# A change to a kernel

A Trainium2 kernel in raw Bass. Each change is traced through the code before it is run; then its result is given, and at the end why.

## The inputs

From the reference program:

~~~python
kernel_name = 'mk_adj_resnorm_d4_adj_r2_29c656'
~~~

The reference program's inputs, by name, type and shape:

~~~text
x: float32 [16, 512, 128]
adj: float32 [512, 512]
L0_gnn_w3_w: float32 [128, 256]
L0_gnn_w3_b: float32 [128]
L0_gnn_u3_w: float32 [128, 128]
L0_gnn_u3_b: float32 [128]
L0_gnn_w4_w: float32 [128, 256]
L0_gnn_w4_b: float32 [128]
L0_gnn_w5_w: float32 [128, 256]
L0_gnn_w5_b: float32 [128]
L0_gnn_u5_w: float32 [128, 128]
L0_gnn_u5_b: float32 [128]
L1_gnn_Theta1: float32 [640, 128]
L1_gnn_bias: float32 [128]
L2_gnn_q: float32 [128, 128]
L2_gnn_k: float32 [128, 128]
L2_gnn_v: float32 [128, 128]
L3_gnn_Ws: float32 [3, 128, 128]
L3_gnn_bias: float32 [128]
~~~

## The kernel

This version passes the check below. Parts that the changes do not touch are left out, as marked.

~~~python
from contextlib import ExitStack
import concourse.bass as bass
from concourse import mybir
F32 = mybir.dt.float32
F32R = mybir.dt.float32r
ALU = mybir.AluOpType
ACT = mybir.ActivationFunctionType
AX_X = mybir.AxisListType.X
P = 128
LANES = 4
STEPS = 5
EPS = 1e-5
STAGES = [("X0", 0)]
for step in range(STEPS):
    STAGES += [("A", 0), ("R", 0), ("U", 0), ("T", 0) if step < STEPS - 1 else ("TL", 0)]
STAGES += [("XA", 1), ("Y", 1), ("YT", 1), ("Z", 1), ("ZT", 1)]
STAGES += [("X2", 2), ("G", 2), ("S", 0), ("S", 1), ("S", 2), ("S", 3), ("O", 2), ("V", 2), ("VT", 2)]
STAGES += [("XA", 3), ("Y", 3), ("YT", 3), ("Z", 3), ("ZT3", 3)]
J = len(STAGES)
W = 3 * 0.216
NORM = [
    ("norm summed", "dve", 0.60, "summed", "bank0"),
    ("norm stats", "dve", 0.81, "stats", "summed"),
    ("norm moments", "dve", 0.37, "moments", "stats"),
    ("norm var_eps", "pool", 0.15, "var_eps", "moments"),
    ("norm neg_mean", "pool", 0.15, "neg_mean", "moments"),
    ("norm rstd", "pool", 0.96, "rstd", "var_eps"),
    ("norm shift", "pool", 0.15, "shift", "neg_mean rstd"),
    ("norm normed", "act", 1.55, "normed", "shift"),
]
NORM_SPLIT = [
    ("norm n_hi", "act", 0.52, "n_hi", "normed"),
    ("norm n_lo", "pool", 1.23, "n_lo", "n_hi"),
]
OPS = {
# ... lines 36 to 107 left out
GIVEN = {op[3]: {kind for kind in OPS for o in OPS[kind] if o[3] == op[3]}
         for ops in OPS.values() for op in ops if op[3]}
NORMS = 4
def given(signal, j):
    return sum(1 for kind, _ in STAGES[:max(j + 1, 0)] if kind in GIVEN[signal])
C_ALL = range(4)
LATE = {}
# ... lines 115 to 136 left out
LATE_FOR = {("XA hi", 1): [("adj lo", c) for c in C_ALL], ("Y t", 1): [("weights lo", 0)],
            ("XA hi", 3): [("lap lo", c) for c in C_ALL]}
LATE_FOR.update({("S masked", c): [("adjT", c)] for c in C_ALL})
DEADLINE = (0.0, 4.0, 8.0, 15.0)
START = (0.0, 4.0, 8.0, 15.0)
TURN = 240.0
HOP = {"pe": 0.28, "act": 0.20, "dve": 0.16, "pool": 0.17, "dma": 0.0}
URGENT = {}
def play(nodes, urgency, start):
    after = {key: [] for key in nodes}
    waits, at, begun = {}, {}, {}
    free = dict.fromkeys(HOP, 0.0)
    ready = {e: set() for e in HOP}
    for key, (e, _, before) in nodes.items():
        before = [b for b in before if b in nodes]
# ... lines 152 to 156 left out
    def choice(e):
        return min(((round(max(free[e], at[key]), 6), round(urgency[key], 6), e, str(key), key) for key in ready[e]),
                   default=None)
# ... lines 160 to 181 left out
    for i, ((name, engine, us, gives, needs), j) in enumerate(ops):
# ... lines 183 to 210 left out
    def parts(begun_before):
        return {(lane, 0, i) for lane in range(LANES) for i in range(n)
                if (begun[lane, b, i] - origin >= period) == begun_before}
    first = {key: nodes[key] for key in parts(False)}
    for key, (engine, us, before) in first.items():
        (name, *_), j = ops[key[2]]
        wanted = LATE_FOR.get((name, STAGES[j][1]), [])
        first[key] = (engine, us, before + wanted)
# ... lines 219 to 225 left out
    first = play(first, urgency, start)
    final = play({key: nodes[key] for key in parts(True)}, urgency, {})
    def entries(times, engine):
        order = sorted((t, key) for key, t in times.items()
                       if (LATE[key] if len(key) == 2 else nodes[key])[0] == engine)
        return [key if len(key) == 2 else (ops[key[2]][0][0], ops[key[2]][1], key[0], int(key in late_part))
                for _, key in order]
# ... lines 233 to 237 left out
    def __init__(self, j, period, begun_before):
        self.j, self.period, self.begun_before = j, period, begun_before
        self.first = isinstance(period, int) and period == begun_before
    def upto(self, signal, j):
        return self.batches(given(signal, J - 1), given(signal, j))
    def now(self, signal):
        return self.upto(signal, self.j)
    def before(self, signal):
        return self.upto(signal, self.j - 1)
    def batches(self, each, more):
        assert (self.period if isinstance(self.period, int) else 1) * each + more - self.begun_before * each >= 1
        return self.period * each + (more - self.begun_before * each)
    def row(self, k):
        return self.period * LANES + (k - self.begun_before * LANES)
def schedule(engine, groups, order, emit, emit_late=None):
    def run(entries, period):
        for entry in entries:
            if len(entry) == 2:
                emit_late(*entry)
            else:
                op, j, lane, begun_before = entry
                emit(op, *STAGES[j], lane, At(j, period, begun_before))
    first, middle, final = order
# ... lines 261 to 264 left out
def resnorm_gnn(nc, x, adj, w3_w, w3_b, u3_w, u3_b, w4_w, w4_b, w5_w, w5_b, u5_w, u5_b,
                theta, bias1, q_w, k_w, v_w, ws, bias3, out):
    B, N, D = x.shape
    assert D == P and N % P == 0 and B % LANES == 0
    C = N // P
    GROUPS = B // LANES
    order = timetable()
    SCORE = 1.0 / (8.0 * float(D) ** 0.5)
    with ExitStack() as ctx:
        def sb(name, shape, dt=F32):
            return ctx.enter_context(nc.sbuf_tensor(name, shape, dt))
        def sem(name):
            return ctx.enter_context(nc.semaphore(name))
        def lanes(name, shape, dt=F32):
            return [sb(f"{name}{k}", shape, dt) for k in range(LANES)]
        At_f = sb("At_f", [P, C, N])
        A_f = sb("A_f", [P, C, N])
# ... lines 282 to 285 left out
        adjT_hi, adjT_lo = sb("adjT_hi", [P, C, N], F32R), sb("adjT_lo", [P, C, N], F32R)
        lapT_hi, lapT_lo = sb("lapT_hi", [P, C, N], F32R), sb("lapT_lo", [P, C, N], F32R)
        W4, W34, W5, U3, U5H, QK, T0, T1, T2, VV, L0, L1, L2 = range(13)
        NW = 13
        w_hi, w_lo = sb("w_hi", [P, NW, P], F32R), sb("w_lo", [P, NW, P], F32R)
        ident = sb("ident", [P, P])
        ones = sb("ones", [P, P])
        cols = sb("cols", [P, 16])
        bias = sb("bias", [P, 4])
        BR, BZ, BV = range(3)
        neg_half = sb("neg_half", [P, C])
        eps = sb("eps", [P, C])
        zeros = sb("zeros", [P, N])
        deg = sb("deg", [P, 7, C])
        x_in = lanes("x_in", [P, C, P])
        x_nat = lanes("x_nat", [P, C, P])
        n_hi, n_lo = lanes("n_hi", [P, C, P], F32R), lanes("n_lo", [P, C, P], F32R)
        hT = lanes("hT", [P, N])
        t_hi, t_lo = lanes("t_hi", [P, N], F32R), lanes("t_lo", [P, N], F32R)
        m_hi, m_lo = lanes("m_hi", [P, N], F32R), lanes("m_lo", [P, N], F32R)
        q_hi, q_lo = lanes("q_hi", [P, N], F32R), lanes("q_lo", [P, N], F32R)
        r_buf, z_buf, v_buf = lanes("r_buf", [P, N]), lanes("z_buf", [P, N]), lanes("v_buf", [P, N])
        stats = lanes("stats", [P, C, 6])
        moments = lanes("moments", [P, C, 2])
        rstd = lanes("rstd", [P, 4, C])
        recip = lanes("recip", [P, C])
        bank0 = [ctx.enter_context(nc.psum_tensor(f"bank0_{k}", [P, N], F32)) for k in range(LANES)]
        bank1 = [ctx.enter_context(nc.psum_tensor(f"bank1_{k}", [P, N], F32)) for k in range(LANES)]
        sig = {s: [sem(f"{s}_{k}") for k in range(LANES)] for s in GIVEN}
        loaded = [sem(f"loaded_{k}") for k in range(LANES)]
        x_nat_free = [sem(f"x_nat_free_{k}") for k in range(LANES)]
        adj_loaded, w_loaded = sem("adj_loaded"), sem("w_loaded")
        bias_loaded, late_loaded = sem("bias_loaded"), sem("late_loaded")
        ident_ready, consts_ready = sem("ident_ready"), sem("consts_ready")
        w_summed, w_turned = sem("w_summed"), sem("w_turned")
        qk_copied, qk_product = sem("qk_copied"), sem("qk_product")
        w_hi_ready, w_lo_ready = sem("w_hi_ready"), sem("w_lo_ready")
        adj_turned = sem("adj_turned")
        adjT_hi_ready, adjT_lo_ready = sem("adjT_hi_ready"), sem("adjT_lo_ready")
        bias_steps = sem("bias_steps")
        adj_hi_ready, adj_lo_ready = sem("adj_hi_ready"), sem("adj_lo_ready")
        adjT_ready = sem("adjT_ready")
        late_w_steps = sem("late_w_steps")
        diag_cleared = sem("diag_cleared")
        dinv_steps, pow_ready = sem("dinv_steps"), sem("pow_ready")
        DEGREES, IS_POSITIVE, SAFE_PARTS, IS_SAFE, HAS_DINV, HAS_NEGATIVE = C, C + 1, C + 3, C + 4, C + 5, C + 6
# ... lines 332 to 338 left out
        qkT = v_buf[1]
        DEG, POSITIVE, ZERO, SAFE, POW, DINV, NEG_DINV = range(7)
        dinv_dram = nc.dram_tensor("dinv_scratch", (N,), F32, kind="Internal").ap()
        adj_rows = adj.rearrange("(c p) n -> p c n", p=P)
        x_rows = x.rearrange("b (c p) d -> b p c d", p=P)
        out_rows = out.rearrange("b (c p) d -> b p c d", p=P)
        block = ctx.enter_context(nc.Block())
        @block.sync
        def _(sp):
            for c in range(C):
                sp.dma_start(A_f[:, c, :], adj_rows[:, c, :]).then_inc(adj_loaded, 16)
            for k in range(LANES):
                sp.dma_start(x_in[k][:], x_rows[k]).then_inc(loaded[k], 16)
            sp.dma_start(late_raw[:, 0:5, :], theta.rearrange("(t f) o -> f t o", f=P)).then_inc(late_loaded, 16)
            sp.dma_start(late_raw[:, 5:8, :], ws.rearrange("k f o -> f k o")).then_inc(late_loaded, 16)
            sp.dma_start(late_raw[:, 8, :], v_w).then_inc(late_loaded, 16)
            sp.wait_ge(dinv_steps, HAS_DINV)
            sp.dma_start(dinv_dram.rearrange("(p c) -> p c", c=C), deg[:, DINV, :]).then_inc(dinv_moved, 16)
            sp.wait_ge(dinv_moved, 16)
            sp.dma_start(dinv_row[:].rearrange("q p c -> q (p c)"), dinv_dram.partition_broadcast(P)).then_inc(dinv_moved, 16)
            with sp.Fori(0, GROUPS - 1) as g:
                for k in range(LANES):
                    sp.wait_ge(sig["summed"][k], g * NORMS + 1)
                    src = x_rows[bass.ds(g * LANES + (k + LANES), 1)].rearrange("a p c d -> (a p) c d")
                    sp.dma_start(x_in[k][:], src).then_inc(loaded[k], 16)
            for k in range(LANES):
                sp.wait_ge(x_nat_free[k], 16 * GROUPS)
        @block.tensor
        def _(pe):
            def three(dst, st_hi, st_lo, mv_hi, mv_lo, start, stop, shared=False):
                pe.matmul(dst, st_hi, mv_hi, start=start, stop=False, skip_group_check=shared)
                pe.matmul(dst, st_hi, mv_lo, start=False, stop=False, skip_group_check=shared)
                return pe.matmul(dst, st_lo, mv_hi, start=False, stop=stop, skip_group_check=shared)
            pe.wait_ge(ident_ready, 1)
            pe.wait_ge(w_loaded, 16 * 7)
            for n, src in enumerate([u5_raw, q_raw, k_raw]):
                mm = pe.transpose(bank1[1][:, n * P:(n + 1) * P], src, ident[:])
            mm.then_inc(w_turned, 1)
            pe.wait_ge(w_summed, 4)
            for n, src in enumerate([w_sum[:, 0:P], w_sum[:, P:2 * P], w_sum[:, 2 * P:3 * P], u3_raw]):
                mm = pe.transpose(bank1[0][:, n * P:(n + 1) * P], src, ident[:])
            mm.then_inc(w_turned, 1)
            pe.wait_ge(qk_copied, 1)
            pe.matmul(bank1[2][:, 0:P], qkT[:, 0:P], qkT[:, P:2 * P], start=True, stop=True).then_inc(qk_product, 1)
            for c in range(C):
                for r in range(C):
                    if c == 0:
                        pe.wait_ge(adj_loaded, 16 * C)
                    mm = pe.transpose(bank0[c][:, r * P:(r + 1) * P], A_f[:, r, c * P:(c + 1) * P], ident[:])
                mm.then_inc(adj_turned, 1)
            pe.wait_ge(w_hi_ready, 3)
            pe.wait_ge(w_lo_ready, 3)
            pe.wait_ge(adjT_hi_ready, C)
            pe.wait_ge(adjT_lo_ready, C)
            def emit(op, kind, layer, k, at):
                def need(signal):
                    pe.wait_ge(sig[signal][k], at.before(signal))
                b0, b1 = bank0[k][:], bank1[k][:]
                def transposes(src):
                    for c in range(C):
                        mm = pe.transpose(bank0[k][:, c * P:(c + 1) * P], src(c), ident[:])
                    mm.then_inc(sig["bank0"][k], 1)
                def rows_hi(dst, mv_hi, mv_lo, start):
                    need("n_hi")
                    for c in range(C):
                        pe.matmul(dst, n_hi[k][:, c, :], mv_hi[:, c, :], start=start and c == 0, stop=False)
                        pe.matmul(dst, n_hi[k][:, c, :], mv_lo[:, c, :], start=False, stop=False)
                def rows_lo(dst, mv_hi):
                    need("n_lo")
                    for c in range(C):
                        mm = pe.matmul(dst, n_lo[k][:, c, :], mv_hi[:, c, :], start=False, stop=(c == C - 1))
                    mm.then_inc(sig["bank1"][k], 1)
                def weight(dst, w, mv_hi, mv_lo, start, stop, shared=False):
                    return three(dst, w_hi[:, w, :], w_lo[:, w, :], mv_hi[k][:], mv_lo[k][:], start, stop, shared)
                mix_hi, mix_lo = (adj_hi, adj_lo) if layer == 1 else (lapT_hi, lapT_lo)
                if op == "X0 turn":
                    if not at.first:
                        need("summed")
                    pe.wait_ge(loaded[k], at.batches(16, 16))
                    transposes(lambda c: x_in[k][:, c, :])
                if op == "A hi":
                    rows_hi(b1, adjT_hi, adjT_lo, True)
                if op == "A lo":
                    rows_lo(b1, adjT_hi)
                if op == "R u3":
                    need("t_hi")
                    need("t_lo")
                    weight(b0, U3, t_hi, t_lo, True, False)
                if op == "R w4":
                    need("m_hi")
                    need("m_lo")
                    weight(b0, W4, m_hi, m_lo, False, True).then_inc(sig["bank0"][k], 1)
                if op == "R w5":
                    weight(b1, W5, m_hi, m_lo, True, False)
                if op == "U w34":
                    need("r_tanh")
                    weight(b0, W34, m_hi, m_lo, False, True, shared=True).then_inc(sig["bank0"][k], 1)
                if op == "U u5":
                    need("q_hi")
                    need("q_lo")
                    weight(b1, U5H, q_hi, q_lo, False, True).then_inc(sig["bank1"][k], 1)
                if op == "T turn":
                    need("h_new")
# ... lines 442 to 451 left out
                        pe.wait_ge(lapT_lo_ready, C)
                    rows_hi(b1, mix_hi, mix_lo, True)
                if op == "XA lo":
                    rows_lo(b1, mix_hi)
                if op == "Y t":
                    if at.first:
                        pe.wait_ge(w_hi_ready, 4)
                        pe.wait_ge(w_lo_ready, 4)
                    need("t_hi")
                    need("t_lo")
                    weight(b0, T1 if layer == 1 else L1, t_hi, t_lo, True, False)
                if op == "Y m":
                    need("m_hi")
                    need("m_lo")
                    weight(b0, T2 if layer == 1 else L2, m_hi, m_lo, False, True).then_inc(sig["bank0"][k], 1)
                if op in ("Y turn", "Z turn", "V turn"):
                    need("hT_copied")
# ... lines 469 to 477 left out
                if op == "G qk":
                    need("t_hi")
                    need("t_lo")
                    weight(b1, QK, t_hi, t_lo, True, True).then_inc(sig["bank1"][k], 1)
                if op == "S scores":
                    if layer == 0:
# ... lines 484 to 488 left out
                if op == "S sum hi":
                    pe.wait_ge(sig["m_hi"][k], at.now("m_hi"))
                    if layer == 0:
                        need("n_hi")
# ... lines 493 to 495 left out
                if op == "S sum lo":
                    pe.wait_ge(sig["m_lo"][k], at.now("m_lo"))
                    pe.matmul(b1, n_hi[k][:, layer, :], m_lo[k][:], start=False, stop=(layer == C - 1))\
                        .then_inc(sig["bank1"][k], 1)
                if op == "O sums":
                    need("e_sum")
                    for r in range(C):
                        mm = pe.matmul(bank0[k][:, 2 * r:2 * r + 2], v_buf[k][:, r * P:(r + 1) * P],
                                       ones[:, 0:2], start=True, stop=True)
                    mm.then_inc(sig["bank0"][k], 1)
                if op == "V v":
                    need("m_hi")
                    need("m_lo")
                    weight(b1, VV, m_hi, m_lo, True, True).then_inc(sig["bank1"][k], 1)
            schedule(pe, GROUPS, order["pe"], emit)
        @block.scalar
        def _(act):
            for dst, src in [(w4_raw, w4_w), (w3_raw, w3_w), (w5_raw, w5_w), (u3_raw, u3_w), (u5_raw, u5_w),
                             (q_raw, q_w), (k_raw, k_w)]:
                act.dma_start(dst, src).then_inc(w_loaded, 16)
            for n, b in enumerate([w3_b, w4_b, w5_b, u3_b, u5_b, bias1, bias3]):
                act.dma_start(cols[:, n:n + 1], b.rearrange("(p a) -> p a", a=1)).then_inc(bias_loaded, 16)
            act.wait_ge(w_turned, 1)
            act.activation(qkT[:, 0:2 * P], bank1[1][:, P:3 * P], ACT.Copy).then_inc(qk_copied, 1)
            act.activation(w_hi[:, U5H, :], bank1[1][:, 0:P], ACT.Copy, scale=0.25).then_inc(w_hi_ready, 1)
            act.wait_ge(w_turned, 2)
            act.activation(w_hi[:, W4:U3 + 1, :], bank1[0][:].rearrange("p (w o) -> p w o", o=P), ACT.Copy, scale=0.5)\
                .then_inc(w_hi_ready, 1)
            act.wait_ge(qk_product, 1)
            act.activation(w_hi[:, QK, :], bank1[2][:, 0:P], ACT.Copy).then_inc(w_hi_ready, 1)
            for c in range(C):
                act.wait_ge(adj_turned, c + 1)
                act.activation(adjT_hi[:, c, :], bank0[c][:], ACT.Copy).then_inc(adjT_hi_ready, 1)
            act.wait_ge(bias_steps, 5)
            def late(what, c):
                if what == "adj hi":
                    act.activation(adj_hi[:, c, :], A_f[:, c, :], ACT.Copy).then_inc(adj_hi_ready, 1)
                if what == "weights hi":
                    act.wait_ge(late_w_steps, 8)
                    act.activation(w_hi[:, T0:L2 + 1, :], late_w[:], ACT.Copy).then_inc(w_hi_ready, 1)
                if what == "lap hi":
                    act.wait_ge(lap_ready, c + 1)
                    act.wait_ge(dinv_steps, HAS_NEGATIVE)
                    act.activation(lapT_hi[:, c, :], A_f[:, c, :], ACT.Copy, scale=deg[:, NEG_DINV, c:c + 1])\
                        .then_inc(lapT_hi_ready, 1)
            def emit(op, kind, layer, k, at):
                def wait(signal):
                    act.wait_ge(sig[signal][k], at.now(signal))
                def copy(signal, dst, src):
                    act.activation(dst, src, ACT.Copy).then_inc(sig[signal][k], 1)
                b0, b1 = bank0[k][:], bank1[k][:]
                if op == "X0 n_hi":
                    act.wait_ge(loaded[k], at.batches(16, 16))
                    act.activation(n_hi[k][:], x_in[k][:], ACT.Copy, scale=2.0).then_inc(sig["n_hi"][k], 1)
                if op == "X0 t_hi":
                    wait("bank0")
                    act.activation(t_hi[k][:], b0, ACT.Copy, scale=2.0).then_inc(sig["t_hi"][k], 1)
                if op == "X0 hT":
                    wait("bank0")
                    act.activation(hT[k][:], b0, ACT.Copy, scale=2.0).then_inc(sig["hT_copied"][k], 1)
                if op == "A m_hi":
                    wait("bank1")
                    copy("m_hi", m_hi[k][:], b1)
                if op == "R r_tanh":
                    wait("bank0")
                    act.activation(r_buf[k][:], b0, ACT.Tanh, bias=bias[:, BR:BR + 1], scale=0.5)\
                        .then_inc(sig["r_tanh"][k], 1)
                if op == "R q_hi":
                    wait("rh")
                    copy("q_hi", q_hi[k][:], r_buf[k][:])
                if op == "U z_tanh":
# ... lines 567 to 569 left out
                if op == "U v_tanh":
                    wait("bank1")
                    act.activation(v_buf[k][:], b1, ACT.Tanh, bias=bias[:, BV:BV + 1]).then_inc(sig["v_tanh"][k], 1)
                if op == "T n_hi":
                    wait("bank0")
                    copy("n_hi", n_hi[k][:], b0)
                if op == "T t_hi":
                    wait("h_new")
                    copy("t_hi", t_hi[k][:], hT[k][:])
                if op == "norm normed":
                    wait("shift")
                    for c in range(C):
                        mm = act.activation(x_nat[k][:, c, :], x_nat[k][:, c, :], ACT.Identity,
                                            bias=rstd[k][:, 3, c:c + 1], scale=rstd[k][:, 2, c:c + 1])
                    mm.then_inc(sig["normed"][k], 1)
                if op == "norm n_hi":
                    wait("normed")
                    copy("n_hi", n_hi[k][:], x_nat[k][:])
                if op == "ZT store":
                    wait("normed")
                    dst = out_rows[bass.ds(at.row(k), 1)].rearrange("a p c d -> (a p) c d")
                    act.dma_start(dst, x_nat[k][:]).then_inc(x_nat_free[k], 16)
                if op == "X t_hi":
                    wait("bank0")
# ... lines 594 to 614 left out
                if op == "S r_tanh":
                    if layer > 0:
                        act.wait_ge(sig["e_sum"][k], at.before("e_sum"))
                    wait("bank0")
                    act.activation(r_buf[k][:], b0, ACT.Tanh, scale=SCORE).then_inc(sig["r_tanh"][k], 1)
                if op == "S s_exp":
                    wait("r_tanh")
                    act.activation(r_buf[k][:], r_buf[k][:], ACT.Exp, scale=8.0).then_inc(sig["s_exp"][k], 1)
                if op == "O m_hi":
                    wait("bank1")
# ... lines 625 to 630 left out
        def _(dve):
            dve.memset(ones[:], 1.0).then_inc(consts_ready, 1)
            dve.memset(eps[:], EPS).then_inc(consts_ready, 1)
            dve.memset(neg_half[:], -0.5).then_inc(consts_ready, 1)
            dve.memset(zeros[:], 0.0).then_inc(consts_ready, 1)
            dve.wait_ge(w_loaded, 16 * 7)
            dve.tensor_tensor(w_sum[:, 0:P], w4_raw[:, 0:P], w4_raw[:, P:2 * P], ALU.add).then_inc(w_summed, 1)
            dve.tensor_tensor(w_sum[:, 3 * P:4 * P], w3_raw[:, 0:P], w3_raw[:, P:2 * P], ALU.add)\
                .then_inc(w_summed, 1)
            dve.tensor_tensor(w_sum[:, 2 * P:3 * P], w5_raw[:, 0:P], w5_raw[:, P:2 * P], ALU.add)\
                .then_inc(w_summed, 1)
            dve.wait_ge(w_summed, 3)
            dve.tensor_tensor(w_sum[:, P:2 * P], w_sum[:, 3 * P:4 * P], w_sum[:, 0:P], ALU.subtract)\
                .then_inc(w_summed, 1)
            dve.wait_ge(bias_loaded, 16 * 7)
            dve.tensor_tensor(cols[:, 9:10], cols[:, 1:2], cols[:, 3:4], ALU.add).then_inc(bias_steps, 1)
            dve.tensor_tensor(cols[:, 10:11], cols[:, 0:1], cols[:, 3:4], ALU.add).then_inc(bias_steps, 1)
            dve.tensor_tensor(bias[:, BV:BV + 1], cols[:, 2:3], cols[:, 4:5], ALU.add).then_inc(bias_steps, 1)
            dve.wait_ge(bias_steps, 2)
            dve.tensor_scalar(bias[:, BR:BR + 1], cols[:, 9:10], 0.5, None, ALU.mult).then_inc(bias_steps, 1)
            dve.tensor_scalar(bias[:, BZ:BZ + 1], cols[:, 10:11], 0.5, None, ALU.mult).then_inc(bias_steps, 1)
            dve.wait_ge(w_hi_ready, 2)
            dve.scalar_tensor_tensor(w_lo[:, U5H, :], bank1[1][:, 0:P], 0.25, w_hi[:, U5H, :].bitcast(F32),
                                     ALU.mult, ALU.subtract).then_inc(w_lo_ready, 1)
            dve.scalar_tensor_tensor(w_lo[:, W4:U3 + 1, :], bank1[0][:].rearrange("p (w o) -> p w o", o=P), 0.5,
                                     w_hi[:, W4:U3 + 1, :].bitcast(F32), ALU.mult, ALU.subtract)\
                .then_inc(w_lo_ready, 1)
            dve.wait_ge(w_hi_ready, 3)
            dve.tensor_tensor(w_lo[:, QK, :], bank1[2][:, 0:P], w_hi[:, QK, :].bitcast(F32), ALU.subtract)\
                .then_inc(w_lo_ready, 1)
            for c in range(C):
                dve.wait_ge(adjT_hi_ready, c + 1)
                dve.tensor_tensor(adjT_lo[:, c, :], bank0[c][:], adjT_hi[:, c, :].bitcast(F32), ALU.subtract)\
                    .then_inc(adjT_lo_ready, 1)
            def late(what, c):
                if what == "weights lo":
                    dve.wait_ge(w_hi_ready, 4)
                    dve.tensor_tensor(w_lo[:, T0:L2 + 1, :], late_w[:], w_hi[:, T0:L2 + 1, :].bitcast(F32),
                                      ALU.subtract).then_inc(w_lo_ready, 1)
                if what == "degree":
                    dve.wait_ge(diag_cleared, c + 1)
                    dve.tensor_reduce(deg[:, DEG, c:c + 1], A_f[:, c, :], AX_X, ALU.add).then_inc(dinv_steps, 1)
                if what == "positive":
                    dve.wait_ge(dinv_steps, DEGREES)
                    dve.tensor_scalar(deg[:, POSITIVE, :], deg[:, DEG, :], 0.0, None, ALU.is_gt)\
                        .then_inc(dinv_steps, 1)
                if what == "safe a":
                    dve.wait_ge(dinv_steps, IS_POSITIVE)
                    dve.tensor_scalar(deg[:, ZERO, :], deg[:, POSITIVE, :], -1.0, 1.0, ALU.mult, ALU.add)\
                        .then_inc(dinv_steps, 1)
                    dve.scalar_tensor_tensor(deg[:, SAFE, :], deg[:, DEG, :], 0.0, deg[:, POSITIVE, :],
                                             ALU.max, ALU.mult).then_inc(dinv_steps, 1)
                if what == "safe b":
                    dve.wait_ge(dinv_steps, SAFE_PARTS)
                    dve.tensor_tensor(deg[:, SAFE, :], deg[:, SAFE, :], deg[:, ZERO, :], ALU.add)\
                        .then_inc(dinv_steps, 1)
                if what == "dinv":
                    dve.wait_ge(pow_ready, 1)
                    dve.tensor_tensor(deg[:, DINV, :], deg[:, POW, :], deg[:, POSITIVE, :], ALU.mult)\
                        .then_inc(dinv_steps, 1)
                if what == "negative":
                    dve.wait_ge(dinv_steps, HAS_DINV)
                    dve.tensor_scalar(deg[:, NEG_DINV, :], deg[:, DINV, :], -1.0, None, ALU.mult)\
                        .then_inc(dinv_steps, 1)
                if what == "lap lo":
                    dve.wait_ge(lapT_hi_ready, c + 1)
                    dve.scalar_tensor_tensor(lapT_lo[:, c, :], A_f[:, c, :], deg[:, NEG_DINV, c:c + 1],
                                             lapT_hi[:, c, :].bitcast(F32), ALU.mult, ALU.subtract)\
                        .then_inc(lapT_lo_ready, 1)
            def emit(op, kind, layer, k, at):
                def wait(signal):
                    dve.wait_ge(sig[signal][k], at.now(signal))
                def low(signal, dst, src, hi):
                    dve.tensor_tensor(dst, src, hi.bitcast(F32), ALU.subtract).then_inc(sig[signal][k], 1)
# ... lines 705 to 739 left out
                if op == "norm summed":
                    if kind == "TL" and not at.first:
                        dve.wait_ge(x_nat_free[k], at.batches(16, 0))
                    wait("bank0")
                    if kind == "VT":
# ... lines 745 to 751 left out
                    else:
                        mm = dve.tensor_tensor(x_nat[k][:], b0.rearrange("p (c d) -> p c d", c=C), x_nat[k][:], ALU.add)
                    mm.then_inc(sig["summed"][k], 1)
                if op == "norm stats":
                    wait("summed")
                    for c in range(C):
                        mm = dve.bn_stats(stats[k][:, c, :], x_nat[k][:, c, :])
                    mm.then_inc(sig["stats"][k], 1)
                if op == "norm moments":
                    wait("stats")
                    dve.tensor_copy(recip[k][:, 0:1], stats[k][:, 0, 1:2])
                    for c in range(C):
                        mm = dve.bn_aggr(moments[k][:, c, :], stats[k][:, c, :])
                    mm.then_inc(sig["moments"][k], 1)
                if op == "X t_lo":
                    wait("t_hi")
                    low("t_lo", t_lo[k][:], b0, t_hi[k][:])
                if op == "XA m_lo":
                    wait("m_hi")
                    low("m_lo", m_lo[k][:], b1, m_hi[k][:])
                if op == "YT n_lo":
# ... lines 773 to 794 left out
        @block.gpsimd
        def _(pool):
            pool.wait_ge(consts_ready, 1)
            pool.affine_select(out=ident[:], in_=ones[:], compare_op=ALU.is_equal, fill=0.0, base=0,
                               pattern=[[-1, P]], channel_multiplier=1).then_inc(ident_ready, 1)
            pool.wait_ge(consts_ready, 4)
            pool.wait_ge(adjT_lo_ready, C)
            def late(what, c):
                def w(i):
                    return late_w[:, i - T0, :]
                def theta_raw(i):
                    return late_raw[:, i, :]
                def ws_raw(i):
                    return late_raw[:, 5 + i, :]
                def zero(n):
                    return zeros[:, 0:n]
                if what == "adj lo":
                    pool.wait_ge(adj_hi_ready, c + 1)
                    pool.tensor_tensor(adj_lo[:, c, :], A_f[:, c, :], adj_hi[:, c, :].bitcast(F32), ALU.subtract)\
                        .then_inc(adj_lo_ready, 1)
                if what == "weights a":
                    pool.wait_ge(late_loaded, 16 * 3)
                    pool.tensor_tensor(w(T2), theta_raw(2), theta_raw(4), ALU.add).then_inc(late_w_steps, 1)
                    pool.tensor_tensor(w(T1), theta_raw(1), theta_raw(3), ALU.add).then_inc(late_w_steps, 1)
                    pool.tensor_tensor(w(L0), ws_raw(0), ws_raw(2), ALU.subtract).then_inc(late_w_steps, 1)
                    pool.tensor_tensor(w(L2), ws_raw(2), ws_raw(2), ALU.add).then_inc(late_w_steps, 1)
                if what == "weights b":
                    pool.tensor_tensor(w(L1), ws_raw(1), zero(P), ALU.add).then_inc(late_w_steps, 1)
                    pool.tensor_tensor(w(VV), late_raw[:, 8, :], zero(P), ALU.add).then_inc(late_w_steps, 1)
                    pool.wait_ge(late_w_steps, 1)
                    pool.tensor_tensor(w(T0), theta_raw(0), w(T2), ALU.subtract).then_inc(late_w_steps, 1)
                    pool.wait_ge(late_w_steps, 7)
                    pool.tensor_tensor(w(T2), w(T2), w(T2), ALU.add).then_inc(late_w_steps, 1)
                if what == "diagonal":
                    pool.wait_ge(adj_lo_ready, c + 1)
                    pool.affine_select(out=A_f[:, c, :], in_=A_f[:, c, :], compare_op=ALU.not_equal, fill=0.0,
                                       base=c * P, pattern=[[-1, N]], channel_multiplier=1).then_inc(diag_cleared, 1)
                if what == "pow":
                    pool.wait_ge(dinv_steps, IS_SAFE)
                    pool.tensor_tensor(deg[:, POW, :], deg[:, SAFE, :], neg_half[:], ALU.pow).then_inc(pow_ready, 1)
                if what == "adjT":
                    pool.tensor_tensor(At_f[:, c, :], adjT_hi[:, c, :].bitcast(F32), adjT_lo[:, c, :].bitcast(F32),
                                       ALU.add).then_inc(adjT_ready, 1)
                if what == "lap rows":
                    pool.wait_ge(adjT_ready, c + 1)
                    pool.wait_ge(dinv_moved, 32)
                    pool.tensor_tensor(A_f[:, c, :].rearrange("q (c p) -> q c p", p=P),
                                       At_f[:, c, :].rearrange("q (c p) -> q c p", p=P),
                                       dinv_row[:].rearrange("q p c -> q c p"), ALU.mult).then_inc(lap_rows_ready, 1)
                if what == "lap diagonal":
                    pool.wait_ge(lap_rows_ready, c + 1)
                    pool.affine_select(out=A_f[:, c, :], in_=A_f[:, c, :], compare_op=ALU.not_equal, fill=0.0,
                                       base=c * P, pattern=[[-1, N]], channel_multiplier=1).then_inc(lap_ready, 1)
            def emit(op, kind, layer, k, at):
                def wait(signal):
                    pool.wait_ge(sig[signal][k], at.now(signal))
                def low(signal, dst, src, hi):
                    pool.tensor_tensor(dst, src, hi.bitcast(F32), ALU.subtract).then_inc(sig[signal][k], 1)
                if op == "T t_lo":
                    wait("t_hi")
                    low("t_lo", t_lo[k][:], hT[k][:], t_hi[k][:])
                if op == "norm var_eps":
                    wait("moments")
                    pool.tensor_tensor(rstd[k][:, 0, :], moments[k][:, :, 1], eps[:], ALU.add)\
                        .then_inc(sig["var_eps"][k], 1)
                if op == "norm neg_mean":
                    wait("moments")
                    pool.tensor_tensor(rstd[k][:, 1, :], zeros[:, 0:C], moments[k][:, :, 0], ALU.subtract)\
                        .then_inc(sig["neg_mean"][k], 1)
                if op == "norm rstd":
                    wait("var_eps")
                    pool.tensor_tensor(rstd[k][:, 2, :], rstd[k][:, 0, :], neg_half[:], ALU.pow)\
                        .then_inc(sig["rstd"][k], 1)
                if op == "norm shift":
                    wait("neg_mean")
                    wait("rstd")
                    pool.tensor_tensor(rstd[k][:, 3, :], rstd[k][:, 1, :], rstd[k][:, 2, :], ALU.mult)\
                        .then_inc(sig["shift"][k], 1)
                if op == "norm n_lo":
                    wait("n_hi")
                    low("n_lo", n_lo[k][:], x_nat[k][:], n_hi[k][:])
                if op == "S e_sum":
                    wait("masked")
                    if layer == 0:
                        pool.tensor_tensor(v_buf[k][:], r_buf[k][:], zeros[:], ALU.add)\
                            .then_inc(sig["e_sum"][k], 1)
                    else:
                        pool.wait_ge(sig["e_sum"][k], at.before("e_sum"))
                        pool.tensor_tensor(v_buf[k][:], v_buf[k][:], r_buf[k][:], ALU.add)\
                            .then_inc(sig["e_sum"][k], 1)
            schedule(pool, GROUPS, order["pool"], emit, late)
_INS = ['x', 'adj', 'L0_gnn_w3_w', 'L0_gnn_w3_b', 'L0_gnn_u3_w', 'L0_gnn_u3_b', 'L0_gnn_w4_w', 'L0_gnn_w4_b',
        'L0_gnn_w5_w', 'L0_gnn_w5_b', 'L0_gnn_u5_w', 'L0_gnn_u5_b', 'L1_gnn_Theta1', 'L1_gnn_bias',
        'L2_gnn_q', 'L2_gnn_k', 'L2_gnn_v', 'L3_gnn_Ws', 'L3_gnn_bias']
def kernel(**inputs):
# ... lines 890 to 895 left out
    for name in _INS:
        a = _np.ascontiguousarray(inputs[name])
        arrays[f"in_{name}"] = a
        args.append(nc.dram_tensor(f"in_{name}", a.shape, _mybir.dt.from_np(a.dtype), kind="ExternalInput").ap())
    shape = _np.asarray(inputs['x']).shape
    args.append(nc.dram_tensor("out_0", shape, _mybir.dt.float32, kind="ExternalOutput").ap())
# ... lines 902 to 905 left out
~~~

## The check

Each version is built for the chip and then run in the instruction-level simulator with its race detector on. The run must end, and the outputs must be finite and agree with the reference within bounds. A version can fail by a data race, a semaphore race, a deadlock, NaN or inf, wrong values, a read of memory that it has not written, or a refusal by the build. The simulator fills memory that was never written with NaN and refuses most reads of bytes that still belong to an earlier tile.

## Change 1, to the kernel above

~~~diff
--- before.py
+++ after.py
@@ -23,10 +23,8 @@
     ("norm stats", "dve", 0.81, "stats", "summed"),
     ("norm moments", "dve", 0.37, "moments", "stats"),
     ("norm var_eps", "pool", 0.15, "var_eps", "moments"),
-    ("norm neg_mean", "pool", 0.15, "neg_mean", "moments"),
     ("norm rstd", "pool", 0.96, "rstd", "var_eps"),
-    ("norm shift", "pool", 0.15, "shift", "neg_mean rstd"),
-    ("norm normed", "act", 1.55, "normed", "shift"),
+    ("norm normed", "dve", 0.60, "normed", "rstd"),
 ]
 NORM_SPLIT = [
     ("norm n_hi", "act", 0.52, "n_hi", "normed"),
@@ -307,19 +305,20 @@
         r_buf, z_buf, v_buf = lanes("r_buf", [P, N]), lanes("z_buf", [P, N]), lanes("v_buf", [P, N])
         stats = lanes("stats", [P, C, 6])
         moments = lanes("moments", [P, C, 2])
-        rstd = lanes("rstd", [P, 4, C])
+        rstd = lanes("rstd", [P, 2, C])
         recip = lanes("recip", [P, C])
         bank0 = [ctx.enter_context(nc.psum_tensor(f"bank0_{k}", [P, N], F32)) for k in range(LANES)]
         bank1 = [ctx.enter_context(nc.psum_tensor(f"bank1_{k}", [P, N], F32)) for k in range(LANES)]
         sig = {s: [sem(f"{s}_{k}") for k in range(LANES)] for s in GIVEN}
         loaded = [sem(f"loaded_{k}") for k in range(LANES)]
         x_nat_free = [sem(f"x_nat_free_{k}") for k in range(LANES)]
-        adj_loaded, w_loaded = sem("adj_loaded"), sem("w_loaded")
+        adj_loaded = [sem(f"adj_loaded_{c}") for c in range(C)]
+        w_loaded = sem("w_loaded")
         bias_loaded, late_loaded = sem("bias_loaded"), sem("late_loaded")
         ident_ready, consts_ready = sem("ident_ready"), sem("consts_ready")
         w_summed, w_turned = sem("w_summed"), sem("w_turned")
-        qk_copied, qk_product = sem("qk_copied"), sem("qk_product")
-        w_hi_ready, w_lo_ready = sem("w_hi_ready"), sem("w_lo_ready")
+        w_hi_ready = sem("w_hi_ready")
+        w_lo_ready = sem("w_lo_ready")
         adj_turned = sem("adj_turned")
         adjT_hi_ready, adjT_lo_ready = sem("adjT_hi_ready"), sem("adjT_lo_ready")
         bias_steps = sem("bias_steps")
@@ -346,8 +345,11 @@
         @block.sync
         def _(sp):
             for c in range(C):
-                sp.dma_start(A_f[:, c, :], adj_rows[:, c, :]).then_inc(adj_loaded, 16)
-            for k in range(LANES):
+                sp.dma_start(A_f[:, c, :], adj_rows[:, c, :]).then_inc(adj_loaded[c], 16)
+            sp.dma_start(x_in[0][:], x_rows[0]).then_inc(loaded[0], 16)
+            for n, b in enumerate([w3_b, w4_b, w5_b, u3_b, u5_b, bias1, bias3]):
+                sp.dma_start(cols[:, n:n + 1], b.rearrange("(p a) -> p a", a=1)).then_inc(bias_loaded, 16)
+            for k in range(1, LANES):
                 sp.dma_start(x_in[k][:], x_rows[k]).then_inc(loaded[k], 16)
             sp.dma_start(late_raw[:, 0:5, :], theta.rearrange("(t f) o -> f t o", f=P)).then_inc(late_loaded, 16)
             sp.dma_start(late_raw[:, 5:8, :], ws.rearrange("k f o -> f k o")).then_inc(late_loaded, 16)
@@ -370,26 +372,22 @@
                 pe.matmul(dst, st_hi, mv_lo, start=False, stop=False, skip_group_check=shared)
                 return pe.matmul(dst, st_lo, mv_hi, start=False, stop=stop, skip_group_check=shared)
             pe.wait_ge(ident_ready, 1)
+            for r in range(C):
+                pe.wait_ge(adj_loaded[r], 16)
+                for c in range(C):
+                    mm = pe.transpose(bank0[c][:, r * P:(r + 1) * P], A_f[:, r, c * P:(c + 1) * P], ident[:])
+                    if r == C - 1:
+                        mm.then_inc(adj_turned, 1)
             pe.wait_ge(w_loaded, 16 * 7)
             for n, src in enumerate([u5_raw, q_raw, k_raw]):
-                mm = pe.transpose(bank1[1][:, n * P:(n + 1) * P], src, ident[:])
+                mm = pe.transpose(bank1[2][:, n * P:(n + 1) * P], src, ident[:])
             mm.then_inc(w_turned, 1)
             pe.wait_ge(w_summed, 4)
             for n, src in enumerate([w_sum[:, 0:P], w_sum[:, P:2 * P], w_sum[:, 2 * P:3 * P], u3_raw]):
-                mm = pe.transpose(bank1[0][:, n * P:(n + 1) * P], src, ident[:])
+                mm = pe.transpose(bank1[3][:, n * P:(n + 1) * P], src, ident[:])
             mm.then_inc(w_turned, 1)
-            pe.wait_ge(qk_copied, 1)
-            pe.matmul(bank1[2][:, 0:P], qkT[:, 0:P], qkT[:, P:2 * P], start=True, stop=True).then_inc(qk_product, 1)
-            for c in range(C):
-                for r in range(C):
-                    if c == 0:
-                        pe.wait_ge(adj_loaded, 16 * C)
-                    mm = pe.transpose(bank0[c][:, r * P:(r + 1) * P], A_f[:, r, c * P:(c + 1) * P], ident[:])
-                mm.then_inc(adj_turned, 1)
             pe.wait_ge(w_hi_ready, 3)
-            pe.wait_ge(w_lo_ready, 3)
-            pe.wait_ge(adjT_hi_ready, C)
-            pe.wait_ge(adjT_lo_ready, C)
+            pe.matmul(bank1[1][:, 0:P], qkT[:, 0:P], qkT[:, P:2 * P], start=True, stop=True).then_inc(w_turned, 1)
             def emit(op, kind, layer, k, at):
                 def need(signal):
                     pe.wait_ge(sig[signal][k], at.before(signal))
@@ -412,15 +410,27 @@
                     return three(dst, w_hi[:, w, :], w_lo[:, w, :], mv_hi[k][:], mv_lo[k][:], start, stop, shared)
                 mix_hi, mix_lo = (adj_hi, adj_lo) if layer == 1 else (lapT_hi, lapT_lo)
                 if op == "X0 turn":
+                    if at.first:
+                        pe.wait_ge(adjT_hi_ready, k + 1)
+                        pe.wait_ge(adjT_lo_ready, k + 1)
                     if not at.first:
                         need("summed")
                     pe.wait_ge(loaded[k], at.batches(16, 16))
                     transposes(lambda c: x_in[k][:, c, :])
                 if op == "A hi":
+                    if at.first and at.j == 1:
+                        pe.wait_ge(adjT_hi_ready, C)
+                        pe.wait_ge(adjT_lo_ready, C)
+                        if k == 1:
+                            pe.wait_ge(w_hi_ready, 4)
+                            pe.wait_ge(w_lo_ready, 3)
                     rows_hi(b1, adjT_hi, adjT_lo, True)
                 if op == "A lo":
                     rows_lo(b1, adjT_hi)
                 if op == "R u3":
+                    if at.first and at.j == 2 and k == 0:
+                        pe.wait_ge(w_hi_ready, 2)
+                        pe.wait_ge(w_lo_ready, 2)
                     need("t_hi")
                     need("t_lo")
                     weight(b0, U3, t_hi, t_lo, True, False)
@@ -455,7 +465,7 @@
                     rows_lo(b1, mix_hi)
                 if op == "Y t":
                     if at.first:
-                        pe.wait_ge(w_hi_ready, 4)
+                        pe.wait_ge(w_hi_ready, 5)
                         pe.wait_ge(w_lo_ready, 4)
                     need("t_hi")
                     need("t_lo")
@@ -513,22 +523,20 @@
             for dst, src in [(w4_raw, w4_w), (w3_raw, w3_w), (w5_raw, w5_w), (u3_raw, u3_w), (u5_raw, u5_w),
                              (q_raw, q_w), (k_raw, k_w)]:
                 act.dma_start(dst, src).then_inc(w_loaded, 16)
-            for n, b in enumerate([w3_b, w4_b, w5_b, u3_b, u5_b, bias1, bias3]):
-                act.dma_start(cols[:, n:n + 1], b.rearrange("(p a) -> p a", a=1)).then_inc(bias_loaded, 16)
-            act.wait_ge(w_turned, 1)
-            act.activation(qkT[:, 0:2 * P], bank1[1][:, P:3 * P], ACT.Copy).then_inc(qk_copied, 1)
-            act.activation(w_hi[:, U5H, :], bank1[1][:, 0:P], ACT.Copy, scale=0.25).then_inc(w_hi_ready, 1)
-            act.wait_ge(w_turned, 2)
-            act.activation(w_hi[:, W4:U3 + 1, :], bank1[0][:].rearrange("p (w o) -> p w o", o=P), ACT.Copy, scale=0.5)\
-                .then_inc(w_hi_ready, 1)
-            act.wait_ge(qk_product, 1)
-            act.activation(w_hi[:, QK, :], bank1[2][:, 0:P], ACT.Copy).then_inc(w_hi_ready, 1)
             for c in range(C):
                 act.wait_ge(adj_turned, c + 1)
                 act.activation(adjT_hi[:, c, :], bank0[c][:], ACT.Copy).then_inc(adjT_hi_ready, 1)
-            act.wait_ge(bias_steps, 5)
+            act.wait_ge(w_turned, 1)
+            act.activation(w_hi[:, U5H, :], bank1[2][:, 0:P], ACT.Copy, scale=0.25).then_inc(w_hi_ready, 1)
+            act.wait_ge(w_turned, 2)
+            act.activation(w_hi[:, W4:U3 + 1, :], bank1[3][:].rearrange("p (w o) -> p w o", o=P), ACT.Copy, scale=0.5)\
+                .then_inc(w_hi_ready, 1)
+            act.activation(qkT[:, 0:2 * P], bank1[2][:, P:3 * P], ACT.Copy).then_inc(w_hi_ready, 1)
+            act.wait_ge(w_turned, 3)
+            act.activation(w_hi[:, QK, :], bank1[1][:, 0:P], ACT.Copy).then_inc(w_hi_ready, 1)
             def late(what, c):
                 if what == "adj hi":
+                    act.wait_ge(adj_loaded[c], 16)
                     act.activation(adj_hi[:, c, :], A_f[:, c, :], ACT.Copy).then_inc(adj_hi_ready, 1)
                 if what == "weights hi":
                     act.wait_ge(late_w_steps, 8)
@@ -557,6 +565,8 @@
                     wait("bank1")
                     copy("m_hi", m_hi[k][:], b1)
                 if op == "R r_tanh":
+                    if at.first and at.j == 2:
+                        act.wait_ge(bias_steps, 5)
                     wait("bank0")
                     act.activation(r_buf[k][:], b0, ACT.Tanh, bias=bias[:, BR:BR + 1], scale=0.5)\
                         .then_inc(sig["r_tanh"][k], 1)
@@ -576,12 +586,6 @@
                 if op == "T t_hi":
                     wait("h_new")
                     copy("t_hi", t_hi[k][:], hT[k][:])
-                if op == "norm normed":
-                    wait("shift")
-                    for c in range(C):
-                        mm = act.activation(x_nat[k][:, c, :], x_nat[k][:, c, :], ACT.Identity,
-                                            bias=rstd[k][:, 3, c:c + 1], scale=rstd[k][:, 2, c:c + 1])
-                    mm.then_inc(sig["normed"][k], 1)
                 if op == "norm n_hi":
                     wait("normed")
                     copy("n_hi", n_hi[k][:], x_nat[k][:])
@@ -642,6 +646,19 @@
             dve.wait_ge(w_summed, 3)
             dve.tensor_tensor(w_sum[:, P:2 * P], w_sum[:, 3 * P:4 * P], w_sum[:, 0:P], ALU.subtract)\
                 .then_inc(w_summed, 1)
+            for c in range(C):
+                dve.wait_ge(adjT_hi_ready, c + 1)
+                dve.tensor_tensor(adjT_lo[:, c, :], bank0[c][:], adjT_hi[:, c, :].bitcast(F32), ALU.subtract)\
+                    .then_inc(adjT_lo_ready, 1)
+            dve.wait_ge(w_hi_ready, 2)
+            dve.scalar_tensor_tensor(w_lo[:, U5H, :], bank1[2][:, 0:P], 0.25, w_hi[:, U5H, :].bitcast(F32),
+                                     ALU.mult, ALU.subtract).then_inc(w_lo_ready, 1)
+            dve.scalar_tensor_tensor(w_lo[:, W4:U3 + 1, :], bank1[3][:].rearrange("p (w o) -> p w o", o=P), 0.5,
+                                     w_hi[:, W4:U3 + 1, :].bitcast(F32), ALU.mult, ALU.subtract)\
+                .then_inc(w_lo_ready, 1)
+            dve.wait_ge(w_hi_ready, 4)
+            dve.tensor_tensor(w_lo[:, QK, :], bank1[1][:, 0:P], w_hi[:, QK, :].bitcast(F32), ALU.subtract)\
+                .then_inc(w_lo_ready, 1)
             dve.wait_ge(bias_loaded, 16 * 7)
             dve.tensor_tensor(cols[:, 9:10], cols[:, 1:2], cols[:, 3:4], ALU.add).then_inc(bias_steps, 1)
             dve.tensor_tensor(cols[:, 10:11], cols[:, 0:1], cols[:, 3:4], ALU.add).then_inc(bias_steps, 1)
@@ -649,22 +666,9 @@
             dve.wait_ge(bias_steps, 2)
             dve.tensor_scalar(bias[:, BR:BR + 1], cols[:, 9:10], 0.5, None, ALU.mult).then_inc(bias_steps, 1)
             dve.tensor_scalar(bias[:, BZ:BZ + 1], cols[:, 10:11], 0.5, None, ALU.mult).then_inc(bias_steps, 1)
-            dve.wait_ge(w_hi_ready, 2)
-            dve.scalar_tensor_tensor(w_lo[:, U5H, :], bank1[1][:, 0:P], 0.25, w_hi[:, U5H, :].bitcast(F32),
-                                     ALU.mult, ALU.subtract).then_inc(w_lo_ready, 1)
-            dve.scalar_tensor_tensor(w_lo[:, W4:U3 + 1, :], bank1[0][:].rearrange("p (w o) -> p w o", o=P), 0.5,
-                                     w_hi[:, W4:U3 + 1, :].bitcast(F32), ALU.mult, ALU.subtract)\
-                .then_inc(w_lo_ready, 1)
-            dve.wait_ge(w_hi_ready, 3)
-            dve.tensor_tensor(w_lo[:, QK, :], bank1[2][:, 0:P], w_hi[:, QK, :].bitcast(F32), ALU.subtract)\
-                .then_inc(w_lo_ready, 1)
-            for c in range(C):
-                dve.wait_ge(adjT_hi_ready, c + 1)
-                dve.tensor_tensor(adjT_lo[:, c, :], bank0[c][:], adjT_hi[:, c, :].bitcast(F32), ALU.subtract)\
-                    .then_inc(adjT_lo_ready, 1)
             def late(what, c):
                 if what == "weights lo":
-                    dve.wait_ge(w_hi_ready, 4)
+                    dve.wait_ge(w_hi_ready, 5)
                     dve.tensor_tensor(w_lo[:, T0:L2 + 1, :], late_w[:], w_hi[:, T0:L2 + 1, :].bitcast(F32),
                                       ALU.subtract).then_inc(w_lo_ready, 1)
                 if what == "degree":
@@ -763,6 +767,12 @@
                     for c in range(C):
                         mm = dve.bn_aggr(moments[k][:, c, :], stats[k][:, c, :])
                     mm.then_inc(sig["moments"][k], 1)
+                if op == "norm normed":
+                    wait("rstd")
+                    for c in range(C):
+                        mm = dve.tensor_scalar(x_nat[k][:, c, :], x_nat[k][:, c, :], moments[k][:, c, 0:1],
+                                               rstd[k][:, 1, c:c + 1], ALU.subtract, ALU.mult)
+                    mm.then_inc(sig["normed"][k], 1)
                 if op == "X t_lo":
                     wait("t_hi")
                     low("t_lo", t_lo[k][:], b0, t_hi[k][:])
@@ -798,7 +808,6 @@
             pool.affine_select(out=ident[:], in_=ones[:], compare_op=ALU.is_equal, fill=0.0, base=0,
                                pattern=[[-1, P]], channel_multiplier=1).then_inc(ident_ready, 1)
             pool.wait_ge(consts_ready, 4)
-            pool.wait_ge(adjT_lo_ready, C)
             def late(what, c):
                 def w(i):
                     return late_w[:, i - T0, :]
@@ -833,6 +842,7 @@
                     pool.wait_ge(dinv_steps, IS_SAFE)
                     pool.tensor_tensor(deg[:, POW, :], deg[:, SAFE, :], neg_half[:], ALU.pow).then_inc(pow_ready, 1)
                 if what == "adjT":
+                    pool.wait_ge(adjT_lo_ready, c + 1)
                     pool.tensor_tensor(At_f[:, c, :], adjT_hi[:, c, :].bitcast(F32), adjT_lo[:, c, :].bitcast(F32),
                                        ALU.add).then_inc(adjT_ready, 1)
                 if what == "lap rows":
@@ -857,19 +867,10 @@
                     wait("moments")
                     pool.tensor_tensor(rstd[k][:, 0, :], moments[k][:, :, 1], eps[:], ALU.add)\
                         .then_inc(sig["var_eps"][k], 1)
-                if op == "norm neg_mean":
-                    wait("moments")
-                    pool.tensor_tensor(rstd[k][:, 1, :], zeros[:, 0:C], moments[k][:, :, 0], ALU.subtract)\
-                        .then_inc(sig["neg_mean"][k], 1)
                 if op == "norm rstd":
                     wait("var_eps")
-                    pool.tensor_tensor(rstd[k][:, 2, :], rstd[k][:, 0, :], neg_half[:], ALU.pow)\
+                    pool.tensor_tensor(rstd[k][:, 1, :], rstd[k][:, 0, :], neg_half[:], ALU.pow)\
                         .then_inc(sig["rstd"][k], 1)
-                if op == "norm shift":
-                    wait("neg_mean")
-                    wait("rstd")
-                    pool.tensor_tensor(rstd[k][:, 3, :], rstd[k][:, 1, :], rstd[k][:, 2, :], ALU.mult)\
-                        .then_inc(sig["shift"][k], 1)
                 if op == "norm n_lo":
                     wait("n_hi")
                     low("n_lo", n_lo[k][:], x_nat[k][:], n_hi[k][:])
~~~

### Trace

1. Hunks in order.
- NORM: `neg_mean` and `shift` are dropped; `normed` moves to DVE and needs `rstd`.
- `rstd` shrinks to [P, 2, C]; `adj_loaded` becomes one semaphore per chunk; `qk_copied` and `qk_product` go.
- SP: per-chunk `adj_loaded[c]`; the bias DMAs move here from ACT.
- PE prologue: the adj transposes come first, r outermost. The u5/q/k transposes go to `bank1[2]`, the w_sum/u3 ones to `bank1[3]`, the QK product to `bank1[1]`. Three blanket waits are removed.
- PE emit: new first-pass waits in "X0 turn", "A hi" and "R u3"; "Y t" waits for `w_hi_ready` 5.
- ACT prologue is reordered; `qkT` now increments `w_hi_ready`; the `bias_steps` wait moves into "R r_tanh"; "adj hi" waits on `adj_loaded[c]`; ACT's "norm normed" is removed.
- DVE prologue is reordered; "weights lo" waits for 5; a new `tensor_scalar` does "norm normed".
- Pool: the `adjT_lo_ready` wait moves into "adjT"; two norm ops are removed; rstd is written to row 1.

2. Semaphore counts. `w_hi_ready`, all from ACT: 1 = U5H, 2 = W4..U3, 3 = `qkT` copy, 4 = QK, 5 = late "weights hi". `w_lo_ready`, from DVE: 1 = U5H, 2 = W4..U3, 3 = QK, 4 = late. `w_turned`, from PE: 1, 2, and 3 = the QK product. "Y t" (5, 4) and "weights lo" (5) match these counts. `adj_turned` gets one increment per c at r = 3, four in all; c + 1 is reached after the last transpose into `bank0[c]`, since matmuls complete in program order.

3. Can the prologue deadlock? DVE does `w_sum` first, needing only `w_loaded`. PE transposes adj (needs `ident_ready`, `adj_loaded[r]`), ACT copies `adjT_hi`, DVE forms `adjT_lo`. PE then passes `w_summed` 4. `w_turned` 1 and 2 release ACT's copies, giving 1, 2, 3; PE's product gives `w_turned` 3; ACT gives 4; DVE gives `w_lo_ready` 3. No cycle appears.

4. `bank0[k]` reuse. The first "X0 turn" waits for `adjT_hi_ready` and `adjT_lo_ready` at k + 1, which are the two readers of `bank0[k]`. DVE's read follows ACT's through `dve.wait_ge(adjT_hi_ready, c + 1)`. Both orders hold.

5. `bank1[2]` in the prologue: who reads it, and in what order?
- ACT reads `bank1[2][:, 0:P]` (count 1).
- ACT reads `bank1[3]` (count 2).
- ACT reads `bank1[2][:, P:3 * P]` for `qkT` (count 3).
- DVE does `dve.wait_ge(w_hi_ready, 2)` and then reads `bank1[2][:, 0:P]` for `w_lo[:, U5H, :]`.
Each bank tensor is [P, N] fp32 with C = 4, N = 512, so 2 KiB, one bank, all four quadrants. The moment count 2 arrives, DVE is released onto `bank1[2]` while ACT starts its very next instruction on the same bank. Nothing orders the two: DVE does not wait for 3, and ACT waits on no DVE signal.

6. Is a read against a read on disjoint columns a conflict? The Trainium skill, page "PSUM — Partial Sum Buffer", states that two engines on one bank and quadrant at once raise a collision error, ScalarE read with VectorE read included, and on disjoint columns too. In the passing code the `qkT` copy came first on ACT, ahead of both counted copies, so `w_hi_ready` 2 covered every ACT read of that bank; the third ACT read was of a different bank. The reorder removed that cover. This is an unordered pair on every schedule, in fully printed lines.

7. `bank1[3]`: ACT's read is count 2 and DVE's read comes after the wait for 2. `bank1[1]`: PE's write gives `w_turned` 3, ACT reads after that, DVE reads after `w_hi_ready` 4. The product reads `qkT` after `pe.wait_ge(w_hi_ready, 3)`. These three are ordered.

8. First "A hi" writes into `bank1[k]` with `start=True`. Are the prologue readers finished?
- k = 0: `bank1[0]` is no longer used in the prologue.
- k = 1: it waits for 4 and 3, covering both readers of `bank1[1]`.
- k = 2: ACT's reads are covered by the wait for 3 before the product. DVE's read is `w_lo_ready` 1. `pe.wait_ge(adjT_lo_ready, C)` covers only DVE instructions that come earlier. But `rows_hi` calls `need("n_hi")`, an ACT signal and not one of DVE's.
- k = 3: the same, with `w_lo_ready` 2.
Lanes 2 and 3 are safe if lane 1's "A hi" or lane 0's "R u3" precedes them on PE. `START = (0.0, 4.0, 8.0, 15.0)` suggests that, but the order comes from `timetable` and `play`, which are left out. The point stays open as a possible second race.

9. Weights at first use. "R u3" for k = 0 waits for 2 and 2, covering W4, W34, W5, U3 and U5H. QK's low part (count 3) is covered for "G qk" by lane 1's wait or by "Y t" at 4. `qkT = v_buf[1]` is rewritten by lane 1's "U v_tanh" after ACT has passed `w_turned` 3, so the product has finished reading it.

10. Biases. `bias_loaded` still receives 7 × 16 = 112. "R r_tanh" at j = 2 (STAGES index 2 is the first "R") waits for `bias_steps` 5, after which BZ, BV and `cols` are complete for later ACT ops of that lane. The condition needs `at.first` to hold at j = 2, the same form as the existing `at.first` in "Y t".

11. New "norm normed". It computes (x − mean) × rstd, equal to the old x × rstd + (−mean × rstd). Both pointer scalars are [P, 1] fp32 in SBUF, starting at partition 0; they have the same dtype, as the Trainium skill page "VectorE: DVE Perf Modes" requires. `moments` is written by DVE; `wait("rstd")` follows Pool's `var_eps`, which waited for "moments", which followed "stats" and "summed", so both the scalar read and the in-place write of `x_nat` are ordered. The next norm's writes to `moments` and `rstd` rows 0 and 1 follow its "summed", which follows readers that waited for "normed". Row indices 0 and 1 fit [P, 2, C].

12. Pool's removed wait `adjT_lo_ready` C. "adjT" now waits for c + 1, which implies `adjT_hi` chunk c. "diagonal" writes `A_f[:, c, :]` after "adj lo" and "adj hi"; ACT runs "adj hi" after its prologue waited for `adj_turned` 4, so PE's reads of `A_f` are complete. `late_raw` and `late_w` are defined in lines 282 to 285, left out; whether they alias buffers that the removed wait protected cannot be traced.

13. Weighing. Counts, deadlock and arithmetic close. The unordered ACT and DVE reads of `bank1[2]` in steps 5 and 6 stand on every schedule and come in the prologue, before any lane op. The lane 2 and 3 overwrites of step 8 are only possible and come later. The forecast is a data race, reported as a PSUM bank conflict on `bank1[2]`.

Verdict before the run: it fails with a data race (chance of passing: 17 in 100).

### Result

The version failed with a data race.

~~~text
PsumBankConflict: PSUM bank conflict (core 0): DVE READ(bank1_2) and the earlier Activation READ(bank1_2) both use PSUM bank 6, partitions 0-31, and nothing orders them: the earlier instruction is Activation instruction #14 and engine DVE is only synchronized with Activation instructions through #13.
Prior Instruction I-3431 : ACT Activation out=[dt.float32@v_buf1_set:[[512, 128], [1, 256]]] in=[dt.float32@bank1_2_set+128:[[512, 128], [1, 256]], 0, 1, 0] func=ActivationFunctionType.Copy  update:S[w_hi_ready]++1
Current Instruction I-4726 : DVE TensorScalarPtr wait:S[w_hi_ready]>=2 out=[dt.float32r@w_lo_set+512:[[1664, 128], [1, 128]]] in=[dt.float32@bank1_2_set:[[512, 128], [1, 128]], 0.25, dt.float32@w_hi_set+512:[[1664, 128], [1, 128]]] op0=AluOpType.mult reverse0=False op1=AluOpType.subtract reverse1=False apply_transpose=False is_tensor_scalar_addr=False is_scalar_tensor_tensor=True is_tensor_tensor_scan=False negate_second_output=False  update:S[w_lo_ready]++1
~~~

## Trying a fix

Steps 5 and 6 found it: DVE's `w_hi_ready` wait for 2 reaches Activation #13, while #14, the `qkT` read of `bank1_2`, gives count 3. DVE must wait for 3. Step 8's open lanes 2 and 3 need lane 1's guard before overwriting `bank1`.

~~~diff
--- before.py
+++ after.py
@@ -422,5 +422,5 @@
                         pe.wait_ge(adjT_hi_ready, C)
                         pe.wait_ge(adjT_lo_ready, C)
-                        if k == 1:
+                        if k > 0:
                             pe.wait_ge(w_hi_ready, 4)
                             pe.wait_ge(w_lo_ready, 3)
@@ -651,5 +651,5 @@
                 dve.tensor_tensor(adjT_lo[:, c, :], bank0[c][:], adjT_hi[:, c, :].bitcast(F32), ALU.subtract)\
                     .then_inc(adjT_lo_ready, 1)
-            dve.wait_ge(w_hi_ready, 2)
+            dve.wait_ge(w_hi_ready, 3)
             dve.scalar_tensor_tensor(w_lo[:, U5H, :], bank1[2][:, 0:P], 0.25, w_hi[:, U5H, :].bitcast(F32),
                                      ALU.mult, ALU.subtract).then_inc(w_lo_ready, 1)
~~~

Count 3 covers all ACT reads of `bank1[2]` and `bank1[3]`, and ACT reaches it without any DVE signal except `w_summed`, which DVE gives earlier. The added PE waits use counts that the prologues alone supply, so no cycle arises. The remaining risk is a hidden fault: buffers aliased in left-out lines may have relied on Pool's removed wait, or on the old PE order. That risk is moderate. Chance of passing: 77 in 100.

The patched version passed the check.

The run confirms DVE's wait for 3 as a cure; nothing was run on a chip. It gives up DVE's overlap with the `qkT` copy. An ACT wait for `w_lo_ready` 1 before that copy would also order the pair. The `if k > 0:` hunk was not tested alone: "need lane 1's guard" rests on left-out order and may add order. "Any DVE signal except `w_summed`" is false: `ident_ready` follows DVE's `consts_ready`.

## Why change 1 failed

The deciding rule comes from the Trainium skill, page "PSUM — Partial Sum Buffer": ScalarE and VectorE may not touch one bank and quadrant at once, even when both only read. Before the change, the `qkT` copy stood ahead of both counted ACT copies, so the same DVE wait for 2 lay behind it. On a chip, overlapping reads would raise a collision error and mostly return wrong data (not run).

The trace in hindsight. The forecast of the trace was right, and steps 5 and 6 decided it.

Steps 8 and 12 rested on left-out lines (`timetable`, `play`, the definitions of `late_raw` and `late_w`). The runs do not settle whether lanes 2 and 3 could overwrite `bank1[k]` in step 8, because the patched version gives those lanes a wait of their own in "A hi". That wait also bears on the weights of step 9. The passing run clears the aliasing doubt of step 12, for the simulator only.

To carry over. When instructions that increment one counting semaphore are reordered or added, list for each PSUM bank the count of one engine's last access and check that the other engine's wait reaches that count, not only the count of the data it consumes, or that some other wait orders the two accesses. ScalarE and VectorE reads of disjoint columns in one bank and quadrant need such an order too, in either direction.
